# A change to a kernel

A Trainium2 kernel in raw Bass. Each change is traced through the code before it is run; then its result is given, and at the end why.

## The inputs

From the reference program:

~~~python
kernel_name = 'mk_perceiver_d1_seqx_r4_670a15'
~~~

The reference program's inputs, by name, type and shape:

~~~text
x: float32 [4, 256, 256]
ctx_1024: float32 [4, 4096, 256]
L0_xattn_w1_w: float32 [256, 256]
L0_xattn_w1_b: float32 [256]
L0_xattn_w2_w: float32 [256, 512]
L0_xattn_w2_b: float32 [256]
L0_attn_q_w: float32 [256, 256]
L0_attn_q_b: float32 [256]
L0_attn_k_w: float32 [256, 256]
L0_attn_k_b: float32 [256]
L0_attn_v_w: float32 [256, 256]
L0_attn_v_b: float32 [256]
L0_attn_o_w: float32 [256, 256]
L0_attn_o_b: float32 [256]
L0_ffn_gate_w: float32 [8, 256]
L0_ffn_wg: float32 [8, 1024, 256]
L0_ffn_wu: float32 [8, 1024, 256]
L0_ffn_wd: float32 [8, 256, 1024]
~~~

## The kernel

This version passes the check below. Parts that the changes do not touch are left out, as marked.

~~~python
import concourse.bass as bass
from concourse import mybir
from contextlib import ExitStack
F32 = mybir.dt.float32
F32R = mybir.dt.float32r
I32 = mybir.dt.int32
BF16 = mybir.dt.bfloat16
ALU = mybir.AluOpType
ACT = mybir.ActivationFunctionType
X_AXIS = mybir.AxisListType.X
P = 128
BATCH, NTOK, D = 4, 256, 256
KEYS = 4096
TOK = BATCH * NTOK
TILES = TOK // P
TPB = NTOK // P
DUOS = TILES // 2
DC = D // P
KT = KEYS // P
BANK = 512
# ... lines 21 to 23 left out
PAIR = 2
# ... lines 25 to 29 left out
UNITS = [(t, hc) for t in range(2) for hc in range(DC)]
# ... lines 31 to 34 left out
WORK = [(b, u) for b in range(BATCH) for u in range(len(UNITS))]
LOOK = 3
GROUP0 = [GROUPS * n for n in range(len(WORK) + 1)]
E, INNER, TOPK = 8, 1024, 2
IC = INNER // P
MAT = D * INNER // P
SLOT_TILES = (TOK * TOPK + E * (P - 1)) // P
# ... lines 42 to 44 left out
EVEN = SLOT_TILES + SLOT_TILES % 2
PLACES = 4
SPARE = P
PICKS = TOPK * TILES
WARM = 5
WARM_SCORES = 3
KEPT = STRIPS * HEADS * QUAD
FILLS = ["queries", "keys", "values"]
GATE_MEAN, GATE_CENTRED = 1, 3
LAST_ROOT, LAST_NORM, LAST_TURN, LAST_BIAS = 2, 3, 4, 5
LAST_ROWS = [(0, 2), (2, 4), (4, 6), (6, 7), (7, 8)]
ROWS_BANK = [7, 7, 1, 2, 3]
# ... lines 57 to 63 stand in the diff
FIRST_AT, SECOND_AT = [1, 2, 3, 5], [4, 6, 7, 8]
ROOT_FIRST, ROOT_SECOND = [0, 1, 2, 4], [3, 5, 6, 7]
ACT_EVICTS = CHUNKS - 1
NORM_SECOND = 5
RAW, SPLIT, VALS = 6, 3, 6
ON_POOL = [[], [2, 4, 6], [2, 4, 6], [2, 4, 6]]
TURN_FREE = [14, 16, 12]
# ... lines 71 to 77 stand in the diff
AHEAD = 4
# ... lines 79 to 84 stand in the diff
    with stack:
        def sb(name, cols, dt=F32):
            return stack.enter_context(nc.sbuf_tensor(name, [P, cols], dt))
        def sem(name):
            return stack.enter_context(nc.semaphore(name))
        x3_dram = nc.dram_tensor("normed_rows", [TOK + SPARE, D], F32).ap()
        sum_dram = nc.dram_tensor("sums_by_token", [TOK + SPARE, D], F32).ap()
        region_a = sb("region_a", 2 * KT * D)
        region_s = sb("region_s", TPB * KEYS)
        region_w = sb("region_w", RAW * DC * BANK)
# ... lines 95 to 109 left out
        _, pT_f, _, headsT_f = cut(region_s, [TILES * D, 4 * BANK, DC * TOK, DC * TOK])
# ... lines 111 to 115 left out
        x3n_f, place_row_f, place_prob_f, _, xrT_f, place_tile_f, _ = cut(
            region_s, [TILES * D, PICKS * P // 2, PARTS * PICKS * EVEN // 2, PICKS * P // 2 - PARTS * PICKS * EVEN // 2,
                       DC * TOK, PARTS * PICKS * EVEN // 2, DC * TOK - PARTS * PICKS * EVEN // 2])
        x3n = x3n_f.rearrange("p (t d) -> p t d", t=TILES)
        place_row = place_row_f.bitcast(BF16).rearrange("p (i r) -> p i r", i=PICKS)
        xrT = xrT_f.rearrange("p (c n) -> p c n", c=DC)
# ... lines 122 to 126 left out
        xr_t = sb("residual", TILES * D)
        xr = xr_t[:, :].rearrange("p (t d) -> p t d", t=TILES)
# ... lines 129 to 132 left out
        def two_parts(name, cols):
            return [stack.enter_context(nc.sbuf_tensor(f"{name}_{part}", [P, cols], F32R)) for part in ("high", "low")]
# ... lines 135 to 142 left out
        w_hi, w_lo = [t[:, 0:RING * DC * BANK].rearrange("p (r c n) -> p r c n", r=RING, c=DC) for t in wide_parts]
# ... lines 144 to 148 left out
        gate = sb("centred_gate", DC * E)[:, :].rearrange("p (c e) -> p c e", c=DC)
# ... lines 150 to 154 left out
        tile_of_token = sb("tile_of_token", PICKS * PAIR, BF16)[:, :].rearrange("p (i a) -> p i a", a=PAIR)
        each_tile = sb("each_tile", EVEN, BF16)[:, :]
# ... lines 157 to 163 left out
        earlier, ones = sb("earlier", P, BF16), sb("ones", P, BF16)
# ... lines 165 to 167 left out
        bn = sb("ln_stats", TILES * 6)[:, :].rearrange("p (t s) -> p t s", t=TILES)
        mv = sb("ln_mean_var", TILES * 2)[:, :].rearrange("p (t s) -> p t s", t=TILES)
        sd, shift = sb("ln_sd", TILES), sb("ln_shift", TILES)
        rstd = sb("ln_rstd", TILES)
# ... lines 172 to 184 left out
        less_top = sb("logits_below_top", TILES * E)[:, :].rearrange("p (t e) -> p t e", t=TILES)
        level = sb("level_with_top", TILES * E)[:, :].rearrange("p (t e) -> p t e", t=TILES)
        nth = sb("choices", TOPK * BLOCKS * E, BF16)[:, :].rearrange("p (n t e) -> p n t e", n=TOPK, t=BLOCKS)
        top = [sb(f"top{n}", TILES) for n in range(TOPK)]
        winner = [sb(f"winner{n}", TILES) for n in range(TOPK)]
        behind, gsum = sb("behind", TILES), sb("gate_sum", TILES)
        lower_i = sb("lower_i", E * (E + 1))[:, :].rearrange("p (e f) -> p e f", e=E)
        weighed = sb("weighed", E * (E + 1))[:, :].rearrange("p (e f) -> p e f", e=E)
        past_first = sb("past_first", TILES * E)[:, :].rearrange("p (t e) -> p t e", t=TILES)
        started = sb("started", E * E)[:, :].rearrange("p (e f) -> p e f", e=E)
        picked_f = sb("picked", TOPK * TILES * E)[:, :]
        picked = picked_f.rearrange("p (n t e) -> p n t e", n=TOPK, t=TILES)
        late_mask, pairs_f = picked_f, late_rows.rearrange("p t d -> p (t d)")[:, 0:P]
        prob, prob_rest = sb("prob", PICKS), sb("prob_rest", PICKS)
        slot, row_i = sb("slot", PICKS, I32), sb("row_i", PICKS, I32)
        row_of_pick, tile_of_pick = [sb(name, PICKS * PAIR, BF16)[:, :].rearrange("p (i a) -> p i a", a=PAIR) for name in ("row_of_pick", "tile_of_pick")]
        prob_parts = sb("prob_parts", PARTS * PICKS * PAIR, BF16)[:, :].rearrange("p (v i a) -> p v i a", v=PARTS, a=PAIR)
        place_tile = place_tile_f.bitcast(BF16).rearrange("p (i v j) -> p i v j", i=PICKS, v=PARTS)
        place_prob = place_prob_f.bitcast(BF16).rearrange("p (i v j) -> p i v j", i=PICKS, v=PARTS)
        beside = sb("spare_or_none", SLOT_TILES)
        weight = sb("weights", SLOT_TILES)
# ... lines 206 to 211 left out
        psum = stack.enter_context(nc.psum_tensor("psum", [P, 8 * BANK], F32))
        bank = [psum[:, n * BANK:(n + 1) * BANK] for n in range(8)]
# ... lines 214 to 235 left out
        proj_done, proj_out = sem("proj_done"), sem("proj_out")
# ... lines 237 to 243 left out
        heads_ready = sem("heads_ready")
        shifted = [sem(f"shifted{b}") for b in range(BATCH)]
        p2c_done, heads_added, sd3_ready, rstd3_ready = sem("p2c_done"), sem("heads_added"), sem("sd3_ready"), sem("rstd3_ready")
        p3_done, p3_act = sem("p3_done"), sem("p3_act")
        gate_centred, behind_scaled = sem("gate_centred"), sem("behind_scaled")
# ... lines 249 to 251 left out
        probs_placed, weights_found = sem("probs_placed"), sem("weights_found")
# ... lines 253 to 255 left out
        tokens_ready, owner_ready = sem("tokens_ready"), sem("owner_ready")
# ... lines 257 to 259 left out
        xg_turned, xgT_high, xgT_ready = sem("xg_turned"), sem("xgT_high"), sem("xgT_ready")
        high_ready, low_ready = sem("high_ready"), sem("low_ready")
        g_done, u_done = sem("g_done"), sem("u_done")
        silu_ready, hid_ready = sem("silu_ready"), sem("hid_ready")
# ... lines 264 to 284 left out
        def group_of(k):
            j, g = divmod(k, 2 * DC)
            return w_up[j % UPS].rearrange("p (g c n) -> p g c n", g=2 * DC, c=DC)[:, g]
# ... lines 288 to 311 left out
        def _(sp):
# ... lines 313 to 359 left out
            def load_up(j):
                n = j % UPS
                rows = expert_of(up_weights, j)
                if j >= UPS:
                    sp.wait_ge(low_ready, (j - UPS + 1) * 4)
# ... lines 365 to 380 left out
            for b in range(BATCH):
                sp.wait_ge(proj_out, FILL_ORDER.index((b, 2)) + 1)
                sp.dma_start(v_wide[0:WIN, b * STRIPS + 1], v_wide[WIN:P, b * STRIPS]).then_inc(shifted[b], 16)
                sp.dma_start(v_wide[WIN:P, b * STRIPS + 1], v_wide[0:WIN, b * STRIPS + 2]).then_inc(shifted[b], 16)
            sp.wait_ge(local_done, len(WORK))
# ... lines 386 to 390 left out
            begin_sums(0, TILES // 2, 2)
            store_rows(0)
            sp.wait_ge(localpv_done, len(WORK))
# ... lines 394 to 396 left out
            begin_sums(TILES // 2, TILES, len(LAST_ROWS))
# ... lines 398 to 411 left out
        def _(pool):
# ... lines 413 to 429 left out
            nc.gpsimd.iota(tile_of_token.rearrange("p (n t) a -> p n t a", n=TOPK), pattern=[[0, TOPK], [P, TILES], [0, PAIR]], base=0,
# ... lines 431 to 455 left out
            nc.gpsimd.iota(each_tile, pattern=[[P, EVEN]], base=0, channel_multiplier=0,
# ... lines 457 to 488 left out
            def root(rows, at, done):
                two = slice(2 * rows, 2 * rows + 2)
                pool.wait_ge(var_ready, at)
                nc.gpsimd.tensor_tensor(sd[:, two], mv[:, two, 1], eps_c[:, :].broadcast_to([P, 2]), ALU.add).then_inc(sd_ready, 1)
# ... lines 493 to 495 left out
            def root_second(b):
                two = slice(2 * b, 2 * b + 2)
                root(b, SECOND_AT[b], ROOT_SECOND[b])
                nc.gpsimd.tensor_tensor(shift[:, two], mv[:, two, 0], rstd[:, two], ALU.mult).then_inc(shifting, 1)
                pool.wait_ge(shifting, b + 1)
                nc.gpsimd.tensor_tensor(shift[:, two], zeros[:, 0:2], shift[:, two], ALU.subtract).then_inc(bias2_ready, 1)
            def rows_biased(b):
# ... lines 503 to 506 left out
                nc.gpsimd.tensor_tensor(part, part, obr[:, :].rearrange("p (a d) -> p a d", a=1).broadcast_to([P, TPB, D]),
                                        ALU.add).then_inc(biased, 1)
            def add_b2(b):
# ... lines 510 to 512 left out
                nc.gpsimd.tensor_tensor(part, part, b2r[:, :].rearrange("p (a d) -> p a d", a=1).broadcast_to([P, TPB, D]),
                                        ALU.add).then_inc(b2_added, 1)
            highs = PAIRS - len(HIGH_ACT)
            for b in range(BATCH):
# ... lines 517 to 520 left out
                for ch in ON_POOL[b]:
                    pool.wait_ge(ctxT_high, b * CHUNKS + ch + 1)
                    nc.gpsimd.tensor_tensor(ctxT_lo[:, split_of(b, ch)], raw[(b * CHUNKS + ch) % RAW], ctxT_hi[:, split_of(b, ch)].bitcast(F32),
                                            ALU.subtract).then_inc(ctxT_low_pool, 1)
# ... lines 525 to 530 left out
                for g in range(PAIRS):
# ... lines 532 to 537 left out
                    if g % 2 == 0:
                        pool.wait_ge(val_high, b * highs + g + 1 - sum(h < g for h in HIGH_ACT))
                        nc.gpsimd.tensor_tensor(val_lo[:, at], part, val_hi[:, at].bitcast(F32), ALU.subtract).then_inc(val_low_pool, 1)
# ... lines 541 to 548 left out
            def root_last(s):
# ... lines 550 to 552 left out
                nc.gpsimd.tensor_tensor(sd[:, part], mv[:, part, 1], eps_c[:, :].broadcast_to([P, count]), ALU.add).then_inc(sd3_ready, 1)
                pool.wait_ge(sd3_ready, s + 1)
                nc.gpsimd.tensor_tensor(rstd[:, part], sd[:, part], minus_half[:, :].broadcast_to([P, count]), ALU.pow).then_inc(rstd3_ready, 1)
            for n, (b, u) in enumerate(WORK):
                pool.wait_ge(inv_ready, n + 1)
                nc.gpsimd.tensor_tensor(local[u], local[u], over_keys(hinv[:, u, :]), ALU.mult).then_inc(normed, 1)
# ... lines 559 to 562 left out
                if n == GATE_CENTRED:
                    pool.wait_ge(heads_ready, GATE_MEAN + 1)
                    nc.gpsimd.tensor_tensor(gate, gwT, gate_mean[:, :].rearrange("p (a e) -> p a e", a=1).broadcast_to([P, DC, E]),
                                            ALU.subtract).then_inc(gate_centred, 1)
                if n == LAST_BIAS:
                    rows_biased(BATCH - 1)
            pool.indirect_dma_start(out=xg[AHEAD - 1], out_offset=None, in_=up_weights.rearrange("e m p (a n) -> (e m p a) n", n=D),
                                    in_offset=bass.IndirectOffsetOnAxis(ap=spare_i[:, 0:1], axis=0)).then_inc(spare_gathered, 16)
            root_last(2)
            for s in range(3, len(LAST_ROWS)):
                root_last(s)
                pool.wait_ge(rstd3_ready, s + 1)
# ... lines 575 to 582 stand in the diff
                    pool.wait_ge(xgT_ready, j - AHEAD + 1)
                pool.indirect_dma_start(
                    out=xg[n], out_offset=None,
                    in_=x3_dram, in_offset=bass.IndirectOffsetOnAxis(ap=token[:, j:j + 1], axis=0)).then_inc(xg_loaded[n], 16)
            def store_results(j):
                n = j % 2
                pool.wait_ge(y_ready, j + 1)
                if j == 0:
                    pool.wait_ge(sums_begun, 32)
                if j > 0:
                    pool.wait_ge(y_stored[1 - n], 16 * ((j - 1) // 2 + 1))
                    pool.wait_ge(paused, j)
                nc.gpsimd.tensor_tensor(pool_pause[:, 0:1], zeros[:, 0:1], zeros[:, 0:1], ALU.add).then_inc(paused, 1)
                pool.indirect_dma_start(
                    out=sum_dram, out_offset=bass.IndirectOffsetOnAxis(ap=token[:, j:j + 1], axis=0),
                    in_=yt[n], in_offset=None, compute_op=ALU.add).then_inc(y_stored[n], 16)
            pool.wait_ge(rstd3_ready, len(LAST_ROWS))
            pool.wait_ge(behind_ready, 1)
            nc.gpsimd.tensor_tensor(behind[:, :], behind[:, :], rstd[:, :], ALU.mult).then_inc(behind_scaled, 1)
# ... lines 602 to 604 left out
            pool.wait_ge(tokens_ready, 1)
# ... lines 606 to 614 left out
            for n in range(SLOT_TILES - ADDED):
                pool.indirect_dma_start(
                    out=back[n], out_offset=None,
                    in_=sum_dram, in_offset=bass.IndirectOffsetOnAxis(ap=token[:, ADDED + n:ADDED + n + 1], axis=0)).then_inc(rows_back[n], 16)
            def scatter_out(j, rows):
                pool.indirect_dma_start(
                    out=out_rows, out_offset=bass.IndirectOffsetOnAxis(ap=token[:, j:j + 1], axis=0),
# ... lines 622 to 629 left out
        def _(act):
# ... lines 631 to 658 left out
            for i in range(BATCH // 2):
                for n in range(2):
                    b = i * 2 + n
                    def ctx_out(ch):
# ... lines 663 to 666 left out
                        elif b > 0:
# ... lines 668 to 702 left out
                    for g in range(PAIRS):
# ... lines 704 to 711 left out
                        elif g % 2 == 1 and k + 1 < PIECES:
# ... lines 713 to 719 left out
            def project_out(b, f):
                act.wait_ge(proj_done, FILL_ORDER.index((b, f)) + 1)
                cols = slice(b * NTOK, (b + 1) * NTOK)
                for c in range(DC):
# ... lines 724 to 726 left out
                    elif f == 1:
# ... lines 728 to 733 left out
                last.then_inc(proj_out, 1)
            def local_softmax(n):
                b, u = WORK[n]
                act.wait_ge(less_max, n + 1)
                nc.scalar.activation(local[u], local[u], ACT.Exp, scale=float(DH) ** -0.5).then_inc(local_exp, 1)
            def local_evict(n):
                b, u = WORK[n]
# ... lines 741 to 744 left out
            def local_out(n):
                b, u = WORK[n]
# ... lines 747 to 752 left out
                last.then_inc(heads_ready, 1)
            def rows_turned3(s):
                t0, t1 = LAST_ROWS[s]
                act.wait_ge(p3_done, s + 1)
                copy(xrT[:, :, t0 * P:t1 * P], bank[ROWS_BANK[s]][:, 0:DC * (t1 - t0) * P].rearrange("p (c n) -> p c n", c=DC)).then_inc(p3_act, 1)
            def high(k):
                if k >= RING:
                    j, g = divmod(k - RING, 2 * DC)
                    act.wait_ge((g_done, u_done)[g // 2], j * 2 + g % 2 + 1)
                copy(w_hi[:, k % RING], group_of(k)).then_inc(high_ready, 1)
# ... lines 763 to 767 left out
            for n in range(len(WORK)):
                local_evict(n)
                if n > 0:
                    local_out(n - 1)
                if n + LOOK < len(WORK):
                    local_softmax(n + LOOK)
                if n == LAST_TURN:
                    rows_turned(BATCH - 1)
                if n in FILL_AT:
# ... lines 777 to 785 stand in the diff
            act.wait_ge(up_loaded[0], 16)
            high(0)
            high(1)
            def tile_step(j):
                n = j % 2
                high(4 * j + 3)
                if j > 0:
                    act.wait_ge(hid_ready, j)
                nc.scalar.activation(silu[n][:, 0:BANK], bank[0], ACT.Silu).then_inc(silu_ready, 1)
                act.wait_ge(g_done, j * 2 + 2)
                nc.scalar.activation(silu[n][:, BANK:INNER], bank[1], ACT.Silu).then_inc(silu_ready, 1)
                if j + 1 < SLOT_TILES:
                    act.wait_ge(up_loaded[(j + 1) % UPS], 16 * ((j + 1) // UPS + 1))
                    high(4 * j + 4)
                if j > 0:
                    tile_hidT(j - 1, 1 - n)
                if j + 1 < SLOT_TILES:
                    high(4 * j + 5)
                    high(4 * j + 6)
            def tile_hidT(j, n):
# ... lines 806 to 816 left out
        def _(dve):
            step = [0]
            def then(ins):
                step[0] += 1
                ins.then_inc(dve_step, 1)
                dve.wait_ge(dve_step, step[0])
            def statistics(two):
                for t in two:
                    last = nc.vector.bn_stats(bn[:, t, :], xr[:, t, :])
                then(last)
# ... lines 827 to 829 left out
            def normalise(s, rows=None):
                two = slice(2 * s, 2 * s + 2)
                if s == 0:
                    dve.wait_ge(sd_ready, FIRST_AT[s])
                    then(nc.vector.reciprocal(rstd[:, two], sd[:, two]))
                else:
                    dve.wait_ge(rstd_ready, ROOT_FIRST[s])
                for t in rows or range(2 * s, 2 * s + 2):
                    nc.vector.tensor_scalar(xn[s][:, t - 2 * s, :], xr[:, t, :], mv[:, t, 0:1], rstd[:, t:t + 1],
                                            ALU.subtract, ALU.mult).then_inc(xn_ready, 1)
# ... lines 840 to 842 left out
            def key_sides():
                dve.wait_ge(third_loaded, 16)
                then(nc.vector.tensor_reduce(side[:, :], head_rows[:, :].rearrange("p (j a) -> p a j", a=SIDES), axis=X_AXIS, op=ALU.add))
                for a in range(SIDES):
                    for c in range(DC):
                        nc.vector.tensor_tensor(kb_side[a][:, c:c + 1], kbc[:, c:c + 1], side[:, a:a + 1], ALU.mult).then_inc(sides_ready, 1)
                dve.wait_ge(sides_ready, SIDES * DC)
            def first_queries():
                dve.wait_ge(proj_done, 1)
                for c in range(DC):
                    last = nc.vector.tensor_scalar(qT[:, c, 0:NTOK], bank[2][:, c * NTOK:(c + 1) * NTOK], qbc[:, c:c + 1], None, ALU.add)
                last.then_inc(proj_out, 1)
            def first_keys():
                dve.wait_ge(proj_done, 2)
                for a in range(SIDES):
                    for c in range(DC):
                        last = nc.vector.tensor_scalar(k_side[:, a, c, 0:NTOK], bank[3][:, c * NTOK:(c + 1) * NTOK], kbc[:, c:c + 1], side[:, a:a + 1],
                                                       ALU.add, ALU.mult)
                last.then_inc(proj_out, 1)
            def first_values():
# ... lines 863 to 866 left out
                last.then_inc(proj_out, 1)
            def local_max(n):
                b, u = WORK[n]
                dve.wait_ge(local_done, n + 1)
                nc.vector.tensor_reduce(hmax[:, u, :], seen_scores(), axis=X_AXIS, op=ALU.max).then_inc(row_max, 1)
# ... lines 872 to 874 left out
                nc.vector.tensor_tensor(by_quad(local[u]), seen_scores(), by_quad(over_keys(hmax[:, u, :])),
                                        ALU.subtract).then_inc(less_max, 1)
            def local_sum(n):
                b, u = WORK[n]
                dve.wait_ge(local_exp, n + 1)
                nc.vector.tensor_reduce(hsum[:, u, :], local[u], axis=X_AXIS, op=ALU.add).then_inc(row_sum, 1)
                dve.wait_ge(row_sum, n + 1)
                nc.vector.reciprocal(hinv[:, u, :], hsum[:, u, :]).then_inc(inv_ready, 1)
            for i in range(BATCH // 2):
                for n in range(2):
                    b = i * 2 + n
                    def ctx_low(b, ch):
                        at = b * CHUNKS + ch
                        dve.wait_ge(ctxT_high, at + 1)
                        nc.vector.tensor_tensor(ctxT_lo[:, at % SPLIT], raw[at % RAW], ctxT_hi[:, at % SPLIT].bitcast(F32),
                                                ALU.subtract).then_inc(ctxT_low_dve, 1)
                    def value_low(g):
                        if g in HIGH_ACT:
                            dve.wait_ge(val_high_act, b * len(HIGH_ACT) + HIGH_ACT.index(g) + 1)
# ... lines 894 to 896 left out
                        nc.vector.tensor_tensor(val_lo[:, at], ctx_sb[n][:, g * PAIR:(g + 1) * PAIR, :], val_hi[:, at].bitcast(F32),
                                                ALU.subtract).then_inc(val_low_dve, 1)
                    def outputs(b):
                        dve.wait_ge(fused_done, b + 1)
                        dve.wait_ge(b2_added, b + 1)
                        for t in range(TPB):
                            part = xr[:, b * TPB + t, :]
                            last = nc.vector.scalar_tensor_tensor(out=part, in0=bank[6 + t][:, 0:D], scalar=linv[:, t:t + 1], in1=part,
                                                                  op0=ALU.mult, op1=ALU.add)
                        last.then_inc(rest_added, 1)
                        dve.wait_ge(rest_added, b + 1)
                        for t in range(TPB):
                            part = xr[:, b * TPB + t, :]
                            last = nc.vector.tensor_tensor(part, part, bank[6 + t][:, D:2 * D], ALU.add)
# ... lines 911 to 914 left out
                    def queries_low(b):
                        for kc in range(DC):
                            dve.wait_ge(queries_high, b * DC + kc + 1)
                            last = nc.vector.scalar_tensor_tensor(out=bf_lo[:, b % 2, kc], in0=bank[2 + kc][:, 0:NTOK],
                                                                  scalar=b1c[:, kc:kc + 1], in1=bf_hi[:, b % 2, kc].bitcast(F32),
                                                                  op0=ALU.add, op1=ALU.subtract)
# ... lines 921 to 926 left out
                    for ch in range(CHUNKS):
# ... lines 928 to 930 left out
                        if b == 0 and ch < ACT_EVICTS:
                            dve.wait_ge(scores_out, (ch + 1) * TPB + FIRST)
                            both = region_s[:, :].rearrange("p (t k) -> p t k", t=TPB)[:, :, ch * BANK:(ch + 1) * BANK]
                            then(nc.vector.tensor_reduce(cmax[:, :, ch], both, axis=X_AXIS, op=ALU.max))
                        for t in range(TPB if b > 0 or ch >= ACT_EVICTS else 0):
                            dve.wait_ge(scores_done, b * (CHUNKS * TPB) + (ch * TPB + t + 1) + FIRST)
                            nc.vector.tensor_scalar(scores[t][:, ch * BANK:(ch + 1) * BANK], score_bank(ch, t), float(D) ** -0.5, LOWEST, ALU.mult, ALU.max,
                                                    accum_out=cmax[:, t, ch:ch + 1]).then_inc(scores_out, 1)
                            if ch == CHUNKS - 1:
                                dve.wait_ge(scores_out, b * (CHUNKS * TPB) + ch * TPB + t + 1 + FIRST)
                                nc.vector.tensor_reduce(nmax[:, t:t + 1], cmax[:, t, :], axis=X_AXIS, op=ALU.max, negate=True).then_inc(max_ready, 1)
# ... lines 942 to 949 left out
                    def probs_low(g):
                        dve.wait_ge(probsT_high, b * PAIRS + g + 1)
                        nc.vector.tensor_tensor(pT_lo[:, g % 2], probs_bank(g).rearrange("p (k n) -> p k n", k=PAIR), pT_hi[:, g % 2].bitcast(F32),
                                                ALU.subtract).then_inc(probsT_ready, 1)
                    for g in range(PAIRS):
# ... lines 955 to 962 left out
                        if b < 2 and g in LATE_NORM:
                            at = (b + 2) * TPB + LATE_NORM.index(g)
# ... lines 965 to 976 left out
                    then(nc.vector.tensor_reduce(lsum[:, :], lpart, axis=X_AXIS, op=ALU.add))
                    then(nc.vector.reciprocal(linv[:, :], lsum[:, :]))
# ... lines 979 to 985 left out
            def output(s):
# ... lines 987 to 990 left out
                nc.vector.tensor_tensor(part, part, bank[ROWS_BANK[s]][:, 0:(t1 - t0) * D].rearrange("p (t d) -> p t d", t=t1 - t0),
                                        ALU.add).then_inc(heads_added, 1)
                dve.wait_ge(heads_added, s + 1)
                statistics(range(t0, t1))
            def normalise_rows(s):
                dve.wait_ge(rstd3_ready, s + 1)
                for t in range(*LAST_ROWS[s]):
                    nc.vector.tensor_scalar(x3n[:, t, :], xr[:, t, :], mv[:, t, 0:1], rstd[:, t:t + 1],
                                            ALU.subtract, ALU.mult).then_inc(x3_ready[s], 1)
# ... lines 1000 to 1002 left out
            for n in range(len(WORK)):
                if n + 1 < len(WORK):
# ... lines 1005 to 1007 left out
                if n + LOOK < len(WORK):
                    local_max(n + LOOK)
                if n == 0:
                    statistics(range(TILES - TPB, TILES))
            def low(k):
                dve.wait_ge(high_ready, k + 1)
                nc.vector.tensor_tensor(w_lo[:, k % RING], group_of(k), w_hi[:, k % RING].bitcast(F32), ALU.subtract).then_inc(low_ready, 1)
            output(2)
            normalise_rows(0)
            normalise_rows(1)
            output(3)
# ... lines 1019 to 1025 stand in the diff
            for n in range(TOPK):
                left = (seen, less_top)[n]
                then(nc.vector.tensor_reduce(top[n][:, :], left, axis=X_AXIS, op=ALU.max))
                then(nc.vector.tensor_tensor(level, left, over_e(top[n]), ALU.is_equal))
                then(nc.vector.tensor_tensor(level, level, ranked, ALU.mult))
                then(nc.vector.tensor_reduce(winner[n][:, :], level, axis=X_AXIS, op=ALU.max))
                nc.vector.tensor_tensor(nth[:, n, 0:TILES, :], ranked, over_e(winner[n]), ALU.is_equal).then_inc(picks_ready, 1)
                dve.wait_ge(picks_ready, n + 1)
                if n == 0:
                    then(nc.vector.scalar_tensor_tensor(out=less_top, in0=nth[:, 0, 0:TILES, :], scalar=LOWEST, in1=seen, op0=ALU.mult, op1=ALU.add))
            nc.vector.tensor_tensor(behind[:, :], top[1][:, :], top[0][:, :], ALU.subtract).then_inc(behind_ready, 1)
            dve.wait_ge(ranks_done, 1)
            counts = bank[5][:, TILES * E:BLOCKS * E]
            ranks = bank[5][:, 0:TILES * E].rearrange("p (t e) -> p t e", t=TILES)
            def over_t(cols):
                return cols.rearrange("p (a e) -> p a e", a=1).broadcast_to([P, TILES, E])
            then(nc.vector.tensor_tensor(started, counts.rearrange("p (e a) -> p e a", a=1).broadcast_to([P, E, E]),
                                         steps[:, :].rearrange("p (a k) -> p a k", a=1).broadcast_to([P, E, E]), ALU.is_gt))
            nc.vector.tensor_tensor(level, ranks, over_t(first_slot[:, :]), ALU.add)
            then(nc.vector.tensor_reduce(need[:, 0:E], started, axis=X_AXIS, op=ALU.add))
            then(nc.vector.tensor_tensor(weighed, need[:, :].rearrange("p (a f) -> p a f", a=1).broadcast_to([P, E, E + 1]), lower_i, ALU.mult))
            then(nc.vector.tensor_reduce(more_at[:, :], weighed, axis=X_AXIS, op=ALU.add))
            then(nc.vector.scalar_tensor_tensor(out=past_first, in0=ranks, scalar=float(P), in1=over_t(more_at[:, :]), op0=ALU.is_ge, op1=ALU.mult))
            then(nc.vector.tensor_tensor(level, level, past_first, ALU.add))
            for n in range(TOPK):
                last = nc.vector.tensor_tensor(picked[:, n], level, nth[:, n, 0:TILES, :], ALU.mult)
            then(last)
            with nc.allow_low_precision(reason="one whole number below 4096 and zeros"):
                then(nc.vector.tensor_reduce(slot[:, :], picked.rearrange("p n t e -> p (n t) e"), axis=X_AXIS, op=ALU.add))
            then(nc.vector.tensor_scalar(row_i[:, :], slot[:, :], P - 1, None, ALU.bitwise_and))
            def twice(cols):
                return cols.rearrange("p (i a) -> p i a", a=1).broadcast_to([P, PICKS, PAIR])
            nc.vector.tensor_tensor(tile_of_pick, twice(slot[:, :]), twice(row_i[:, :]), ALU.subtract)
            then(nc.vector.tensor_copy(row_of_pick, twice(row_i[:, :])))
            def pairs(cols, n):
                return cols.rearrange("p i (h a) -> p i h a", a=PAIR) if len(cols.shape) == 3 else cols.rearrange(
                    "p (i h a) -> p i h a", i=1, a=PAIR).broadcast_to([P, n, cols.shape[1] // PAIR, PAIR])
            def per_pick(cols, n):
                return cols.rearrange("p i (h a) -> p i h a", h=1).broadcast_to([P, cols.shape[1], n // PAIR, PAIR])
            is_tile = pairs(place_tile[:, :, 0], PICKS)
            then(nc.vector.tensor_tensor(is_tile, pairs(each_tile, PICKS), per_pick(tile_of_pick, EVEN), ALU.is_equal))
            nc.vector.tensor_scalar(place_tile[:, :, 1], place_tile[:, :, 0], row_number[:, :], None, ALU.mult)
            nc.vector.tensor_tensor(pairs(place_tile[:, :, 2], PICKS), is_tile, per_pick(tile_of_token, EVEN), ALU.mult).then_inc(tiles_placed, 1)
            for n in range(PLACES):
                part = slice(n * PICKS // PLACES, (n + 1) * PICKS // PLACES)
                nc.vector.tensor_tensor(pairs(place_row[:, part], PICKS), pairs(row_numbers, PICKS // PLACES), per_pick(row_of_pick[:, part], P),
                                        ALU.is_equal).then_inc(places_ready, 1)
            dve.wait_ge(gate_exp, 1)
            then(nc.vector.tensor_scalar(gsum[:, :], behind[:, :], 1.0, None, ALU.add))
            then(nc.vector.reciprocal(prob[:, 0:TILES], gsum[:, :]))
            then(nc.vector.tensor_tensor(prob[:, TILES:PICKS], behind[:, :], prob[:, 0:TILES], ALU.mult))
            dve.wait_ge(inverse_done, 1)
# ... lines 1078 to 1091 stand in the diff
                dve.wait_ge(xg_turned, j + 1)
                nc.vector.tensor_copy(xgT_hi[:, n], bank[7][:, 0:DC * P]).then_inc(xgT_high, 1)
                dve.wait_ge(xgT_high, j + 1)
                nc.vector.tensor_tensor(xgT_lo[:, n], bank[7][:, 0:DC * P], xgT_hi[:, n].bitcast(F32), ALU.subtract).then_inc(xgT_ready, 1)
            def tile_hid(j, n, half):
                dve.wait_ge(silu_ready, j * 2 + half + 1)
                dve.wait_ge(u_done, j * 2 + half + 1)
                cols = slice(half * BANK, (half + 1) * BANK)
                return nc.vector.tensor_tensor(hid[n][:, cols], silu[n][:, cols], bank[2 + half], ALU.mult)
            def tile_y(j, n):
                dve.wait_ge(y_done, j + 1)
                if j == 0:
                    dve.wait_ge(tokens_ready, 2)
                if j > 1:
                    dve.wait_ge(y_stored[n], 16 * (j // 2))
                if j < SLOT_TILES - 1:
                    nc.vector.tensor_scalar(yt[n], bank[6][:, 0:D], weight[:, j:j + 1], None, ALU.mult).then_inc(y_ready, 1)
                else:
                    dve.wait_ge(shared_added, 1)
# ... lines 1111 to 1122 stand in the diff
                elif j + 1 < SLOT_TILES:
                    low(4 * j + 4)
                    tile_xgT(j + 1, 1 - n)
                tile_hid(j, n, 0)
                if j + 1 < SLOT_TILES:
                    low(4 * j + 5)
# ... lines 1129 to 1134 stand in the diff
                if j == SLOT_TILES - 1:
                    dve.wait_ge(tokens_turned, 1)
                    nc.vector.tensor_scalar(same, bank[7][:, 0:P], before_last[:, :], None, ALU.is_equal).then_inc(same_found, 1)
                if j > 0:
                    tile_y(j - 1, 1 - n)
                if j == 1:
                    then(nc.vector.tensor_tensor(begun, more_start, more_at[:, 1:E].rearrange("p (a e) -> p a e", a=1).broadcast_to([P, MORE, E - 1]),
                                                 ALU.is_ge))
                    with nc.allow_low_precision(reason="a count up to 7"):
                        nc.vector.tensor_reduce(owner[:, :], begun, axis=X_AXIS, op=ALU.add).then_inc(owner_ready, 1)
            dve.wait_ge(y_ready, ADDED + 1)
            dve.wait_ge(rows_back[0], 16)
            nc.vector.tensor_tensor(back[0], yt[ADDED % 2], back[0], ALU.add).then_inc(rows_added, 1)
            dve.wait_ge(rows_back[1], 16)
            dve.wait_ge(shared_done, 1)
            nc.vector.tensor_tensor(back[1], back[1], bank[7][:, 0:D], ALU.add).then_inc(shared_added, 1)
            tile_y(SLOT_TILES - 1, 0)
        @block.tensor
        def _(pe):
# ... lines 1154 to 1195 left out
            def local_score(n):
                b, u = WORK[n]
# ... lines 1198 to 1220 left out
            for i in range(BATCH // 2):
                for n in range(2):
# ... lines 1223 to 1294 left out
                    for g in range(PAIRS):
# ... lines 1296 to 1299 left out
                        if b == BATCH - 1 and g == 4:
                            pe.wait_ge(proj_out, 1)
                            project(0, 2, bank[2])
                    if b + 1 == BATCH:
                        pe.wait_ge(masks_ready, 1 + TPB)
                        pe.wait_ge(proj_out, len(FILLS))
# ... lines 1306 to 1309 left out
            def local_turn(n, g):
                b, u = WORK[n]
# ... lines 1312 to 1317 left out
            def local_weigh(n):
                b, u = WORK[n]
                t, hc = UNITS[u]
                if n > 0:
                    pe.wait_ge(heads_ready, n)
                else:
                    pe.wait_ge(x1_ready, BATCH + FIRST)
                if t == 0:
                    pe.wait_ge(proj_out, FILL_ORDER.index((b, 2)) + 1)
                else:
                    pe.wait_ge(shifted[b], 32)
                if n == GATE_MEAN:
                    for c in range(DC):
                        nc.tensor.matmul(mean_sum, even_share[:, :], gwT[:, c, :], start=c == 0, stop=c == DC - 1)
                for strip, lo, hi in ([(0, 0, P)] if t == 0 else [(1, 0, WIN), (2, WIN, P)]):
                    for g in range(GROUPS):
                        at = GROUP0[n] + g
                        pe.wait_ge(localT_ready, at + 1)
                        for k, h in blocks(u, g):
                            last = nc.tensor.matmul(bank[6][k * QUAD:(k + 1) * QUAD, lo:hi], v_wide[:, b * STRIPS + strip, hc * HPC + h, :],
                                                    pT[:, at % 4, k, lo:hi], start=g == 0, stop=g == GROUPS - 1)
                last.then_inc(localpv_done, 1)
            def project_next(b, f):
                pe.wait_ge(x2T_ready, b + 1)
                if (b, f) != (1, 0):
                    pe.wait_ge(proj_out, FILL_ORDER.index((b, f)))
# ... lines 1344 to 1346 left out
                    pe.wait_ge(heads_added, 2)
                project(b, f, bank[7])
            local_score(1)
            pe.wait_ge(x1_ready, BATCH + FIRST)
            project_next(1, 0)
            local_score(2)
            project_next(1, 1)
            def output_rows(s):
                pe.wait_ge(heads_ready, ROWS_HEADS[s])
# ... lines 1356 to 1362 stand in the diff
                for t in range(t0, t1):
                    for c in range(DC):
                        last = nc.tensor.matmul(bank[ROWS_BANK[s]][:, (t - t0) * D:(t - t0 + 1) * D], headsT[:, c, t * P:(t + 1) * P],
                                                owT[:, c, :], start=c == 0, stop=c == DC - 1)
                last.then_inc(p2c_done, 1)
            def rows_turn3(s):
# ... lines 1369 to 1377 stand in the diff
                last.then_inc(p3_done, 1)
            def logits(s):
# ... lines 1380 to 1386 stand in the diff
                if n + LOOK < len(WORK):
                    if WORK[n + LOOK][1] == 0:
                        pe.wait_ge(proj_out, FILL_ORDER.index((WORK[n + LOOK][0], 1)) + 1)
                    local_score(n + LOOK)
# ... lines 1391 to 1400 stand in the diff
                if n in FILL_AT:
                    project_next(*FILL_AT[n])
                if n in ROWS_AT:
                    output_rows(ROWS_AT[n])
# ... lines 1405 to 1418 stand in the diff
            logits(4).then_inc(p3_done, 1)
            def keep_warm(times):
                for _ in range(times):
                    nc.tensor.matmul(bank[7][:, 0:D], zeros[:, 0:P], zeros[:, 0:D], start=True, stop=True)
            for n in range(TOPK):
                keep_warm(WARM_ROUTED[n])
                pe.wait_ge(picks_ready, n + 1)
                ranks = bank[5][:, 0:BLOCKS * E].rearrange("p (t e) -> p t e", t=BLOCKS)
                nc.tensor.matmul(ranks, earlier[:, :], nth[:, n], start=n == 0, stop=False)
                for t in range(TILES):
                    last = nc.tensor.matmul(ranks[:, t + 1:], ones[:, :], nth[:, n, t:t + 1, :].broadcast_to([P, TILES - t, E]),
                                            start=False, stop=n == TOPK - 1 and t == TILES - 1)
            last.then_inc(ranks_done, 1)
            keep_warm(WARM_ROUTED[2])
            pe.wait_ge(tiles_placed, 1)
            for i in range(PICKS):
                pe.wait_ge(places_ready, i * PLACES // PICKS + 1)
                nc.tensor.matmul(bank[6][:, 0:2 * EVEN], place_row[:, i, :], place_tile[:, i, 0:2].rearrange("p v j -> p (v j)"),
                                 start=i == 0, stop=False)
# ... lines 1438 to 1448 stand in the diff
                if j > 0:
                    pe.wait_ge(xgT_ready, j)
                for c in range(DC):
                    last = turn(bank[7][:, c * P:(c + 1) * P], xg[n][:, c * P:(c + 1) * P])
                last.then_inc(xg_turned, 1)
            def turn_hid(j, n):
                pe.wait_ge(hid_ready, j + 1)
                if j > 0:
                    pe.wait_ge(hidT_ready, j * 2)
# ... lines 1458 to 1462 left out
            def tile_up(j, n):
                for g in range(2 * DC):
                    pe.wait_ge(low_ready, j * 4 + g + 1)
# ... lines 1466 to 1469 left out
                    elif g == 2 and j > 0:
                        pe.wait_ge(hid_ready, j)
                    for c in range(DC):
                        cols = slice(c * P, (c + 1) * P)
                        parts = ((xgT_hi, w_lo), (xgT_hi, w_hi), (xgT_lo, w_hi))
                        for m, (rows, w) in enumerate(parts):
                            if g == 0 and c == 0 and m == 2:
                                pe.wait_ge(xgT_ready, j + 1)
                            last = nc.tensor.matmul(bank[g], rows[:, n, cols], w[:, (4 * j + g) % RING, c, :],
                                                    start=c == 0 and m == 0, stop=c == DC - 1 and m == len(parts) - 1)
                    last.then_inc((g_done, u_done)[g // 2], 1)
# ... lines 1481 to 1492 left out
                    rows = w_down[n][:, ic * D:(ic + 1) * D]
                    last = nc.tensor.matmul(to[:, 0:D], hidT[n][:, ic * P:(ic + 1) * P], rows,
                                            start=ic == 0, stop=ic == IC - 1)
                    if ic == IC - 1:
                        last.then_inc(y_done, 1)
            keep_warm(WARM_ROUTED[4])
            tile_turn(0)
            for _ in range(WARM_ROUTED[5]):
                nc.tensor.matmul(bank[5][:, 0:D], zeros[:, 0:P], zeros[:, 0:D], start=True, stop=True)
# ... lines 1502 to 1507 stand in the diff
            pe.wait_ge(tokens_wide, 1)
            turn(bank[7][:, 0:P], last_tokens).then_inc(tokens_turned, 1)
            tile_down(SLOT_TILES - 2, 1, range(TPG))
            turn_hid(SLOT_TILES - 1, 0)
            tile_down(SLOT_TILES - 2, 1, range(TPG, IC))
            pe.wait_ge(silu_ready, 2 * SLOT_TILES)
            tile_down(SLOT_TILES - 1, 0, range(TPG), bank[0])
            pe.wait_ge(same_found, 1)
            pe.wait_ge(y_ready, ADDED + 1)
# ... lines 1517 to 1552 left out
~~~

## The check

Each version is built for the chip and then run in the instruction-level simulator with its race detector on. The run must end, and the outputs must be finite and agree with the reference within bounds. A version can fail by a data race, a semaphore race, a deadlock, NaN or inf, wrong values, a read of memory that it has not written, or a refusal by the build. The simulator fills memory that was never written with NaN and refuses most reads of bytes that still belong to an earlier tile.

## Change 1, to the kernel above

~~~diff
--- before.py
+++ after.py
@@ -57,7 +57,7 @@
 ROWS_HEADS = [len(UNITS), 2 * len(UNITS), 3 * len(UNITS), len(WORK) - 2, len(WORK)]
 BLOCKS = TILES + 1
 WARM_ROUTED = [1, 1, 6, 4, 2, 1]
-RING = 3
+RING = 4
 UPS = 3
 SETUP_AT, SETUP_BANK = CHUNKS - 3, [6, 7, 3, 3]
 LATE_STATS, LATE_ROOT, LATE_NORM, LATE_TURN, LATE_COPY = 4, 10, [9, 11], 12, 14
@@ -71,7 +71,8 @@
 PARTS = 3
 FILL_AT = {0: (2, 0), 1: (2, 1), 3: (1, 2), 6: (3, 0), 7: (3, 1), 8: (2, 2), 11: (3, 2)}
 ROWS_AT = {5: 0, 10: 1}
-TURNS_AT = {12: 0, 13: 1}
+TURNS_AT = {9: 0, 12: 1}
+LOGITS_AT = {11: 0, 14: 1}
 ROOTS_AT = {8: 0, 13: 1}
 FILL_ORDER = [(0, 0), (0, 1), (0, 2), (1, 0), (1, 1)] + list(FILL_AT.values())
 HIGH_ACT = [5, 9, 13]
@@ -79,6 +80,7 @@
 EPS = 1e-5
 LOWEST = -3.0e38
 MASKED = -1.0e30
+LOGITS0 = 2 * P
 FIRST = 1
 def perceiver(nc, x, ctx, ctx_cols, first_weights, w2_b, second_weights, third_weights, o_b, up_weights, down_weights, out):
     stack = ExitStack()
@@ -575,8 +577,6 @@
                 for t in range(*LAST_ROWS[s]):
                     nc.gpsimd.tensor_scalar(x3n[:, t, :], xr[:, t, :], mv[:, t, 0:1], rstd[:, t:t + 1],
                                             ALU.subtract, ALU.mult).then_inc(x3_ready[s], 1)
-            pool.wait_ge(high_ready, 1)
-            nc.gpsimd.tensor_tensor(w_lo[:, 0], group_of(0), w_hi[:, 0].bitcast(F32), ALU.subtract).then_inc(low_ready, 1)
             def gather_rows(j):
                 n = j % AHEAD
                 if j >= AHEAD:
@@ -777,9 +777,10 @@
                     project_out(*FILL_AT[n])
                 if n in TURNS_AT:
                     rows_turned3(TURNS_AT[n])
+                if n == len(WORK) - 2:
+                    rows_turned3(2)
                 if n == LAST_NORM:
                     rows_normed(BATCH - 1)
-            rows_turned3(2)
             local_out(len(WORK) - 1)
             for s in range(3, len(LAST_ROWS)):
                 rows_turned3(s)
@@ -1019,7 +1020,7 @@
             normalise_rows(2)
             output(4)
             dve.wait_ge(p3_done, len(LAST_ROWS) + 1)
-            seen = bank[0][:, 0:TILES * E].rearrange("p (t e) -> p t e", t=TILES)
+            seen = bank[6][:, LOGITS0:LOGITS0 + TILES * E].rearrange("p (t e) -> p t e", t=TILES)
             def over_e(col):
                 return col[:, :].rearrange("p (t a) -> p t a", a=1).broadcast_to([P, TILES, E])
             ranked = priority[:, :].rearrange("p (a e) -> p a e", a=1).broadcast_to([P, TILES, E])
@@ -1078,14 +1079,7 @@
             found = bank[6][:, 0:2 * EVEN].rearrange("p (v j) -> p v j", v=2)[:, :, 0:SLOT_TILES]
             then(nc.vector.tensor_scalar(beside[:, :], found[:, 0], minus_spare[:, :], spare_row[:, :], ALU.mult, ALU.add))
             nc.vector.tensor_tensor(token[:, :], beside[:, :], found[:, 1], ALU.add).then_inc(tokens_ready, 1)
-            then(nc.vector.tensor_copy(prob_parts[:, 0], twice(prob[:, :])))
-            then(nc.vector.tensor_tensor(prob_rest[:, :], prob[:, :], prob_parts[:, 0, :, 0], ALU.subtract))
-            then(nc.vector.tensor_copy(prob_parts[:, 1], twice(prob_rest[:, :])))
-            then(nc.vector.tensor_tensor(prob_parts[:, 2], twice(prob_rest[:, :]), prob_parts[:, 1], ALU.subtract))
-            for v in range(PARTS):
-                last = nc.vector.tensor_tensor(pairs(place_prob[:, :, v], PICKS), is_tile, per_pick(prob_parts[:, v], EVEN), ALU.mult)
-            last.then_inc(probs_placed, 1)
-            dve.wait_ge(low_ready, 1)
+            low(0)
             low(1)
             low(2)
             def tile_xgT(j, n):
@@ -1111,12 +1105,18 @@
                     nc.vector.scalar_tensor_tensor(out=yt[n], in0=bank[0][:, 0:D], scalar=weight[:, j:j + 1], in1=back[1],
                                                    op0=ALU.mult, op1=ALU.add).then_inc(y_ready, 1)
             tile_xgT(0, 0)
-            dve.wait_ge(weights_found, 1)
-            nc.vector.tensor_reduce(weight[:, :], bank[6][:, 0:PARTS * EVEN].rearrange("p (v j) -> p j v", v=PARTS)[:, 0:SLOT_TILES],
-                                    axis=X_AXIS, op=ALU.add).then_inc(tokens_ready, 1)
+            low(3)
+            then(nc.vector.tensor_copy(prob_parts[:, 0], twice(prob[:, :])))
+            then(nc.vector.tensor_tensor(prob_rest[:, :], prob[:, :], prob_parts[:, 0, :, 0], ALU.subtract))
+            then(nc.vector.tensor_copy(prob_parts[:, 1], twice(prob_rest[:, :])))
+            then(nc.vector.tensor_tensor(prob_parts[:, 2], twice(prob_rest[:, :]), prob_parts[:, 1], ALU.subtract))
+            for v in range(PARTS):
+                last = nc.vector.tensor_tensor(pairs(place_prob[:, :, v], PICKS), is_tile, per_pick(prob_parts[:, v], EVEN), ALU.mult)
+            last.then_inc(probs_placed, 1)
             for j in range(SLOT_TILES):
                 n = j % 2
-                low(4 * j + 3)
+                if j > 0:
+                    low(4 * j + 3)
                 if j == 0:
                     tile_xgT(1, 1)
                     low(4)
@@ -1129,6 +1129,10 @@
                 tile_hid(j, n, 1).then_inc(hid_ready, 1)
                 if j + 1 < SLOT_TILES:
                     low(4 * j + 6)
+                if j == 0:
+                    dve.wait_ge(weights_found, 1)
+                    nc.vector.tensor_reduce(weight[:, :], bank[6][:, 0:PARTS * EVEN].rearrange("p (v j) -> p j v", v=PARTS)[:, 0:SLOT_TILES],
+                                            axis=X_AXIS, op=ALU.add).then_inc(tokens_ready, 1)
                 if j == 2:
                     nc.vector.tensor_copy(before_last[:, :], token[:, ADDED:ADDED + 1])
                     nc.vector.tensor_copy(last_tokens, token[:, ADDED + 1:ADDED + 2].broadcast_to([P, P])).then_inc(tokens_wide, 1)
@@ -1356,7 +1360,7 @@
                 if s == 0:
                     pe.wait_ge(x2T_ready, BATCH)
                 elif s == 1:
-                    pe.wait_ge(proj_out, FILL_ORDER.index((2, 2)) + 1)
+                    pe.wait_ge(p3_act, 1)
                 else:
                     pe.wait_ge(less_max, len(WORK))
                 t0, t1 = LAST_ROWS[s]
@@ -1369,9 +1373,9 @@
                 t0, t1 = LAST_ROWS[s]
                 pe.wait_ge(heads_added, s + 1)
                 if s == 0:
+                    pe.wait_ge(proj_out, FILL_ORDER.index((2, 2)) + 1)
+                elif s == 1:
                     pe.wait_ge(proj_out, len(FILL_ORDER))
-                if s == 1:
-                    pe.wait_ge(p3_act, 1)
                 for c in range(DC):
                     for t in range(t0, t1):
                         last = turn(bank[ROWS_BANK[s]][:, (c * (t1 - t0) + t - t0) * P:(c * (t1 - t0) + t - t0 + 1) * P], xr[:, t, c * P:(c + 1) * P])
@@ -1380,7 +1384,7 @@
                 pe.wait_ge(p3_act, s + 1)
                 for t in range(*LAST_ROWS[s]):
                     for c in range(DC):
-                        last = nc.tensor.matmul(bank[0][:, t * E:(t + 1) * E], xrT[:, c, t * P:(t + 1) * P], gate[:, c, :],
+                        last = nc.tensor.matmul(bank[6][:, LOGITS0 + t * E:LOGITS0 + (t + 1) * E], xrT[:, c, t * P:(t + 1) * P], gate[:, c, :],
                                                 start=c == 0, stop=c == DC - 1)
                 return last
             for n in range(len(WORK)):
@@ -1391,10 +1395,14 @@
                 pe.wait_ge(normed, n + 1)
                 local_turn(n, 0)
                 local_turn(n, 1)
+                if n > 0:
+                    if n in LOGITS_AT:
+                        pe.wait_ge(heads_ready, n - 1)
+                        pe.wait_ge(gate_centred, 1)
+                        logits(LOGITS_AT[n])
+                    local_weigh(n - 1)
                 if n == len(WORK) - LOOK:
                     output_rows(2)
-                if n > 0:
-                    local_weigh(n - 1)
                 if n == LAST_TURN:
                     pe.wait_ge(proj_out, FILL_ORDER.index((BATCH - 1, 0)))
                     rows_turn(BATCH - 1)
@@ -1405,14 +1413,12 @@
                 if n in TURNS_AT:
                     rows_turn3(TURNS_AT[n])
                 if n == len(WORK) - 2:
+                    rows_turn3(2)
                     output_rows(3)
-                    pe.wait_ge(gate_centred, 1)
-                    logits(0)
-            rows_turn3(2)
-            logits(1)
+            pe.wait_ge(heads_ready, len(WORK) - 1)
+            logits(2)
             local_weigh(len(WORK) - 1)
             rows_turn3(3)
-            logits(2)
             output_rows(4)
             logits(3)
             rows_turn3(4)
@@ -1438,11 +1444,12 @@
                 last = nc.tensor.matmul(bank[6][:, EVEN:2 * EVEN], place_row[:, i, :], place_tile[:, i, 2], start=False, stop=i == PICKS - 1)
             last.then_inc(inverse_done, 1)
             keep_warm(WARM_ROUTED[3])
-            pe.wait_ge(probs_placed, 1)
-            for i in range(PICKS):
-                last = nc.tensor.matmul(bank[6][:, 0:PARTS * EVEN], place_row[:, i, :], place_prob[:, i].rearrange("p v j -> p (v j)"),
-                                        start=i == 0, stop=i == PICKS - 1)
-            last.then_inc(weights_found, 1)
+            def place_weights():
+                pe.wait_ge(probs_placed, 1)
+                for i in range(PICKS):
+                    last = nc.tensor.matmul(bank[6][:, 0:PARTS * EVEN], place_row[:, i, :], place_prob[:, i].rearrange("p v j -> p (v j)"),
+                                            start=i == 0, stop=i == PICKS - 1)
+                last.then_inc(weights_found, 1)
             def tile_turn(j):
                 n = j % AHEAD
                 pe.wait_ge(xg_loaded[n], 16 * (j // AHEAD + 1))
@@ -1502,6 +1509,10 @@
             for j in range(SLOT_TILES):
                 n = j % 2
                 tile_up(j, n)
+                if j == 0:
+                    place_weights()
+                if j == 1:
+                    pe.wait_ge(tokens_ready, 2)
                 if 0 < j < SLOT_TILES - 1:
                     tile_down(j - 1, 1 - n)
             pe.wait_ge(xgT_ready, SLOT_TILES)
~~~

### Trace

1. The hunks, in order.
- `RING = 4`: ring depth of `w_hi`/`w_lo`, and the wait inside `high(k)`.
- `TURNS_AT`, new `LOGITS_AT`: loop trips for bank 7 turns and for logits.
- `LOGITS0 = 2 * P`: column 256 of bank 6.
- Pool: its `low(0)` subtraction goes, with its `high_ready` wait and `low_ready` increment.
- ACT: `rows_turned3(2)` moves to trip 14.
- DVE: `seen` read from bank 6; `low(0)` and `low(3)` added; prob placing later; `weight` reduce moves into tile 0.
- PE: waits of `output_rows(1)` and `rows_turn3`; logits to bank 6; new logits places; `rows_turn3(2)` earlier; `place_weights` after `tile_up(0)`; a `tokens_ready` wait at j == 1.

2. Ring, size. `w_hi, w_lo = [t[:, 0:RING * DC * BANK]...` now takes 4·2·512 = 4096 columns of `wide_parts`. The allocation is in left-out lines, so neither the total nor the fit can be formed.

3. Ring, write after read. `high(k)` with k >= 4 uses `divmod(k - RING, 2 * DC)`. For k = 4: j 0, g 0, so `g_done >= 1`. For k = 5: `g_done >= 2`. For k = 6: `u_done >= 1`. For k = 7: `u_done >= 2`. Each is the matmul group that last read slot k % 4. `low(k)` waits `high_ready >= k + 1`, which follows that wait. Slot reuse is therefore ordered.

4. Did the old ring wait order anything else? With RING 3, `high(4 * j + 3)` gave `divmod(4j, 4)` = (j, 0), so ACT waited `g_done >= 2j + 1`. The next engine work in `tile_step` is
`nc.scalar.activation(silu[n][:, 0:BANK], bank[0], ACT.Silu)`.
Only `if j > 0: act.wait_ge(hid_ready, j)` lies between them. The later `act.wait_ge(g_done, j * 2 + 2)` comes after that activation and protects bank 1. So the first Silu's wait for its matmul was the ring wait.

5. The same with RING 4. Trip j = 0: `high(3)` has k < RING, so no wait at all. Silu then reads bank 0 with no `g_done` wait printed. Trip j = 1: `high(7)` waits `u_done >= 2`, tile 0's last group. `hid_ready >= 1` is tile 0's product. Silu of tile 1 needs `g_done >= 3`, since tile 1's g = 0 makes the third increment. Middle trip j = 5: `high(23)` waits `u_done >= 10`, `hid_ready >= 5`; the needed value is `g_done >= 11`.

6. Could another wait supply it? At the end of `tile_step(0)`, `high(5)` and `high(6)` wait `g_done >= 2` and `u_done >= 1`, all tile 0. `up_loaded` is a load of weights. `tile_hidT(j - 1, ...)` in trip j comes after the Silu. The printed body of `tile_step` is whole up to `def tile_hidT`; lines 806 to 816 are left out, and nothing printed there can be assumed. On PE, `tile_up(1)` issues the g = 0 matmuls to bank 0 with `start=c == 0 and m == 0`, and increments `g_done` only after the last. ACT's Silu of tile 1 has `u_done >= 2` and `hid_ready >= 1` met before those matmuls need to have finished. In tile 1 the six matmuls on bank 0 and the Silu read are unordered. The Trainium skill's PSUM page says TensorE writing and ScalarE reading one bank and quadrant at once raises a collision, with no arbitration. The suspicion holds: a race on bank 0, and possibly stale Silu input.

7. Pool removal. The removed `low_ready` increment is replaced by DVE's `low(0)`, which waits `high_ready >= 1`. PE's count `low_ready >= j * 4 + g + 1` now comes from DVE alone, in order 0, 1, 2, 3, then 4 to 6, then 7. For j = 0, `low(3)` is ahead of the loop and `if j > 0` skips the second. The count matches.

8. Does `low(3)` before the loop deadlock? It needs `high(3)`, which has no ring wait. `tile_xgT(0, 0)` before it needs `xg_turned` from PE's `tile_turn(0)`, issued before `tile_up(0)`. No cycle.

9. `place_weights`. PE runs it after `tile_up(0)` and waits `probs_placed`, which DVE sets before its loop. DVE in j = 0 goes through `tile_xgT(1, 1)`, lows 4 to 6 and the hid products, then waits `weights_found`; none of the printed waits is seen to need PE past `tile_up(0)`, and the call of tile 1's turn is in left-out lines. `tile_down(0)` on bank 6 comes after `tokens_ready >= 2`, so the weights are read before bank 6 is overwritten. DVE's `found` reads precede `probs_placed` on its queue, and the `tokens_ready` read is earlier than the later `then` waits. Closed as far as printed.

10. Logits in bank 6. `local_weigh` writes columns 0 to 127; logits write 256 to 319. With `start`, `first_mm` clears bits over the whole bank and quadrants, but a logits group (two matmuls) and a `local_weigh` are never interleaved on PE, so no partial sum is hit. Against ACT's reads: at n = 11 the last weigh issued is 9, and `heads_ready >= 10` covers its readout. At n = 14, the wait is 13, covering weigh 12. After the loop, 15 covers weigh 14. `logits(3)` follows `output_rows(4)`, waiting `heads_ready >= 16`. DVE reads `seen` after `p3_done` reaches 6. Ordered.

11. Bank 7. Trip 9 `rows_turn3(0)` waits `heads_added >= 1` and `proj_out >= 11`, since (2, 2) has index 10. Trip 10 `output_rows(1)` waits `p3_act >= 1`. Trip 11 projects (3, 2); the `heads_added, 2` wait is there but its condition is left out. Trip 12 `rows_turn3(1)` waits `heads_added >= 2` and `proj_out >= 12`. ACT copies at 9 and 12, matching.

12. `rows_turn3(2)` at trip 14 waits `heads_added >= 3`, from DVE's `output(2)` after its loop. Whether that loop needs PE's trip 15 lies in left-out lines 1004 to 1007. Printed parts, such as `local_sum(15)` needing ACT's `local_softmax(15)` at trip 12, do not close a cycle.

13. Weighing. Bank moves, token counts and ring reuse hold in the printed code. The fault met on every schedule is the lost order of step 5: changing `RING` shifted the wait in `high(4 * j + 3)` from the current tile's g = 0 to the previous tile's last group, and the first Silu on `bank[0]` has no other wait. A race detector that looks at ordering should flag the PE write against the ACT read. A build refusal over ring space remains possible but cannot be seen. The forecast is a data race.

Verdict before the run: it fails with a data race (chance of passing: 4 in 100).

### Result

The version failed with a data race.

~~~text
PsumBankConflict: PSUM bank conflict (core 0): PE WRITE(psum) and the earlier Activation READ(psum) both use PSUM bank 0, partitions 0-31, and nothing orders them: the earlier instruction is Activation instruction #314 and engine PE is only synchronized with Activation instructions through #311.
Prior Instruction I-2041 : ACT Activation out=[dt.float32@region_w_set+3584:[[6144, 128], [1, 512]]] in=[dt.float32@psum_set:[[4096, 128], [1, 512]], 0, 1, 0] func=ActivationFunctionType.Silu  update:S[silu_ready]++1
Current Instruction I-6442 :  PE Matmult wait:S[xgT_high]>=1 out=[dt.float32@psum_set:[[4096, 128], [1, 512]]] in=[dt.float32r@wide_low_set:[[4096, 128], [1, 512]], dt.float32r@turned_high_set:[[1024, 128], [1, 128]]] start_tensor_calc=True stop_tensor_calc=False tile_size=(128, 128) tile_position=(0, 0) 
~~~

## Trying a fix

Steps 5 and 6 found it. The reader is tile 0's first `Silu`; the writer, waiting `xgT_high>=1`, opens tile 0's first group on bank 0. `tile_step` must wait `g_done >= 2j + 1` itself; restoring `RING = 3` would undo the deeper ring.

~~~diff
--- before.py
+++ after.py
@@ -793,4 +793,5 @@
                 if j > 0:
                     act.wait_ge(hid_ready, j)
+                act.wait_ge(g_done, j * 2 + 1)
                 nc.scalar.activation(silu[n][:, 0:BANK], bank[0], ACT.Silu).then_inc(silu_ready, 1)
                 act.wait_ge(g_done, j * 2 + 2)
~~~

Each first `Silu` now follows the last bank 0 matmul of its own tile, as with the old ring. That group needs only weights split earlier and `xgT_ready`, so no printed cycle arises. The message's row of 4096 columns in `wide_low_set` matches four ring slots. A later fault in `place_weights`, the slot reuse or the left-out waits could still be hidden, but the printed orders hold, so a pass is likely. Chance of passing: 86 in 100.

The patched version passed the check.

The run confirms that the added wait cures the fault in the simulator; the patched version was not run on a chip. It adds no order beyond what the read needs and gives up no part of the change. Two phrases of the forecast are loose to the point of error: the last tile writes `bank[0]` again in `tile_down(SLOT_TILES - 1, ...)`, so `Silu` follows the g = 0 group; and "only" overlooks the `xgT_high` wait that the message shows, which stands in left-out lines of the tensor block.

## Why change 1 failed

The rule is that two engines on one PSUM bank and quadrant must be ordered; it is in the message and in the Trainium skill's PSUM page. Before the change, the reuse wait of the shorter ring gave that order. A chip can meet the fault: by the code, `Silu` can run before the matmul has written its data, and that page says an overlap raises an error and mostly spoils the colliding read (not run).

The trace in hindsight. Steps 4 and 5 decided it: they derive the lost wait and note that at j = 0 "`high(3)` has k < RING, so no wait at all", the tile where the run stopped. Step 6 follows tile 1 instead, the same missing order one trip later. Step 12 misnames its left-out lines, which are 1005 to 1007, since line 1004 (`if n + 1 < len(WORK):`) is printed.

The program was built, so step 2's open fit is settled. The patched version passes with the ring, the logits, the turns and `place_weights` unchanged, so the doubts left in steps 9, 11 and 12 are settled for the simulator. Those steps rested partly on left-out lines: the call for tile 1's turn, the condition on `heads_added, 2`, and the DVE loop.

To carry over. When a ring's depth changes, recompute each reuse wait and list what else it ordered on that engine: a wait for slot reuse may also be the only wait guarding a later access, such as a read of a PSUM bank.
